# A change to a kernel

A Trainium2 kernel in raw Bass. Each change is traced through the code before it is run; then its result is given, and at the end why.

## The inputs

The reference program's inputs, by name, type and shape:

~~~text
L0_attn_x: float32 [2, 2048, 256]
L0_attn_Wq: float32 [256, 256]
L0_attn_Wk: float32 [256, 256]
L0_attn_Wv: float32 [256, 256]
L0_attn_Wu: float32 [256, 256]
L0_attn_Wo: float32 [256, 256]
L0_ffn_W_r: float32 [256, 256]
L0_ffn_W_k: float32 [256, 256]
L0_ffn_W_v: float32 [256, 256]
L0_ffn_mu_r: float32 [256]
L0_ffn_mu_k: float32 [256]
~~~

## The kernel

This version passes the check below. Parts that the changes do not touch are left out, as marked.

~~~python
from contextlib import ExitStack
import concourse.bass as bass
from concourse import mybir
F32 = mybir.dt.float32
F32R = mybir.dt.float32r
I32 = mybir.dt.int32
ALU = mybir.AluOpType
ACT = mybir.ActivationFunctionType
AX_X = mybir.AxisListType.X
P = 128
D = 256
HALVES = D // P
HEAD = 16
HEADS = D // HEAD
TILES = 4
BLOCK = TILES * P
ROW = TILES * D
BANK = 512
LN_EPS = 1e-5
NORM_EPS = 1e-12
RSQRT_MAGIC = 0x5F3759DF
STEP_SCALE = 0.375 ** 0.2
CUBIC_B = -2.2515998
CUBIC_C = 2.281366
HELD = 5
FFN_W = ("ffn_k", "ffn_r", "ffn_v")
ATT_W = ("k", "u", "q")
FFN = [(1, b) for b in range(8)] + [(2, b) for b in range(8)]
def macaron(nc, x, w_t, mu_r, mu_k, out):
    tokens = x.shape[0]
    batches, seq = 2, tokens // 2
    NB = tokens // BLOCK
    BB = seq // BLOCK
    assert x.shape[1] == D and NB == 8 and BB == 4
    with ExitStack() as ctx:
        def sb(name, shape, dt=F32):
            return ctx.enter_context(nc.sbuf_tensor(name, shape, dt))
        def sem(name):
            return ctx.enter_context(nc.semaphore(name))
# ... lines 40 to 42 left out
        raw_ffn = silu_u[:, 4 * ROW:4 * ROW + 2 * HALVES * D].rearrange("p (n c e) -> p n c e", n=2, c=HALVES)
        raw_att = q_store[:, 3 * ROW:3 * ROW + 3 * HALVES * D].rearrange("p (n c e) -> p n c e", n=3, c=HALVES)
        wv = sb("wv", [P, HALVES, D])
        ffn_hi = sb("ffn_hi", [P, 3, HALVES, D], F32R)
        ffn_lo = sb("ffn_lo", [P, 3, HALVES, D], F32R)
# ... lines 48 to 74 left out
        mix = sb("mix", [P, 2, HALVES, BLOCK])
        mix_k_hi = sb("mix_k_hi", [P, HALVES, BLOCK], F32R)
        mix_k_lo = sb("mix_k_lo", [P, HALVES, BLOCK], F32R)
        mix_r_hi = sb("mix_r_hi", [P, HALVES, BLOCK], F32R)
        mix_r_lo = sb("mix_r_lo", [P, HALVES, BLOCK], F32R)
        act_k = sb("act_k", [P, HALVES, BLOCK])
        act_hi = sb("act_hi", [P, HALVES, BLOCK], F32R)
        act_lo = sb("act_lo", [P, HALVES, BLOCK], F32R)
# ... lines 83 to 101 left out
        psK = ctx.enter_context(nc.psum_tensor("psK", [P, 2, BANK], F32))
        psRV = ctx.enter_context(nc.psum_tensor("psRV", [P, 2, BANK], F32))
        psA = ctx.enter_context(nc.psum_tensor("psA", [P, 2, BANK], F32))
        psX = ctx.enter_context(nc.psum_tensor("psX", [P, 2, BANK], F32))
        s_x0 = [sem(f"s_x0_{t}") for t in range(TILES)]
        s_x_in = [sem(f"s_x_in_{b}") for b in range(NB)]
        s_w_in = {name: sem(f"s_w_in_{name}") for name in (*FFN_W, *ATT_W, "v", "o")}
# ... lines 109 to 114 left out
        s_wmean = sem("s_wmean")
        s_wcen = sem("s_wcen")
        s_ffn_hi = sem("s_ffn_hi")
        s_ffn_lo = [sem(f"s_ffn_lo_{name}") for name in FFN_W]
# ... lines 119 to 128 left out
        s_mix = sem("s_mix")
        s_halo = sem("s_halo")
        s_hi_k = sem("s_hi_k")
        s_hi_r = sem("s_hi_r")
        s_lo_k = sem("s_lo_k")
        s_lo_r = sem("s_lo_r")
        s_k = sem("s_k")
        s_relu = sem("s_relu")
        s_act_hi = sem("s_act_hi")
        s_sq = sem("s_sq")
        s_act = sem("s_act")
        s_act_lo = sem("s_act_lo")
# ... lines 141 to 186 left out
        NEWTON_OPS = 8
        LAST = len(FFN) - 1
        PLAIN = 12
        def lows(n):
            return 2 * (n + 1) - 2 * (n >= PLAIN)
        def row(tile, block, start=0, n=ROW):
            return tile[:, block * ROW + start:block * ROW + start + n]
        def tile_row(tile, block, t):
            return row(tile, block, t * D, D)
        def q_half(a, m):
            return row(q_store, a % HELD, m * BLOCK, BLOCK)
        def added(n):
            stage, b = FFN[n]
            return (s_x1 if stage == 1 else s_x3), 2 * (b + 1)
        def mix_part(n, rk, h):
            return 4 * n + (2 * rk + h if n == 0 else 2 * h + rk) + 1
        xn_vector = {0: (0, 1, 2)}
        def normalized(n, t):
            vector = t in xn_vector.get(n, ())
            tiles = sorted((m, u) for m in range(n + 1) for u in range(TILES)
                           if (u in xn_vector.get(m, ())) == vector)
            return (s_xn0 if vector else s_xn), tiles.index((n, t)) + 1
        def prev_part(n, rk, h):
            return mix_part(n, rk, h) + n + 1
        def gate_of(n):
            if n > NB and n % 2:
                return k_tok[:].rearrange("p (g t) d -> p g (t d)", g=2)
            return gate[:]
        def last_of(t):
            return (psA, psK)[t % 2][:, t // 2, 0:D]
        def mean_of(name):
            bank, half = {"k": (0, 0), "u": (1, 0), "q": (1, 1), "v": (0, 1)}[name]
            return psX[:, bank, half * D:(half + 1) * D]
        def by_head(ap):
            return ap.rearrange("p (g e) -> p g e", e=HEAD)
        def norm_half(engine, g):
            tiles = by_head(gout[:, 2 * g:2 * g + 2, :].rearrange("p t d -> p (t d)"))
            n = heads // 2
            return engine.tensor_tensor(
                tiles, tiles, head_rn[:, g * n:(g + 1) * n].unsqueeze(2).to_broadcast([P, n, HEAD]), ALU.mult)
        block = ctx.enter_context(nc.Block())
        def raw_of(i):
            return raw_ffn_v[:] if FFN_W[i] == "ffn_v" else raw_ffn[:, i, :, :]
        def weight_rows(name):
            return w_t[name].rearrange("(c p) e -> p c e", p=P)
        @block.sync
        def _(sp):
            def load_x(b):
                sp.dma_start(row(xs, b).rearrange("p (t d) -> p t d", t=TILES),
                             x[b * BLOCK:(b + 1) * BLOCK, :].rearrange("(t p) d -> p t d", p=P)
                             ).then_inc(s_x_in[b], 16)
            def store_x(b):
                sp.wait_ge(s_x3, 2 * (b + 1))
                sp.dma_start(out[b * BLOCK:(b + 1) * BLOCK, :].rearrange("(t p) d -> p t d", p=P),
                             row(xs, b).rearrange("p (t d) -> p t d", t=TILES)).then_inc(s_out, 16)
            for t in (0, 1):
                sp.dma_start(tile_row(xs, 0, t), x[t * P:(t + 1) * P, :]).then_inc(s_x0[t], 16)
            sp.dma_start(raw_ffn[:, 0, :, :], weight_rows("ffn_k")).then_inc(s_w_in["ffn_k"], 16)
            sp.dma_start(raw_att[:, 0, :, :], weight_rows("k")).then_inc(s_w_in["k"], 16)
            load_x(1)
            sp.dma_start(raw_ffn[:, 1, :, :], weight_rows("ffn_r")).then_inc(s_w_in["ffn_r"], 16)
            sp.dma_start(raw_ffn_v[:], weight_rows("ffn_v")).then_inc(s_w_in["ffn_v"], 16)
            for n in (1, 2):
                sp.dma_start(raw_att[:, n, :, :], weight_rows(ATT_W[n])).then_inc(s_w_in[ATT_W[n]], 16)
            sp.dma_start(wv[:], weight_rows("v")).then_inc(s_w_in["v"], 16)
            load_x(2)
            sp.dma_start(wo[:], weight_rows("o")).then_inc(s_w_in["o"], 16)
            for b in range(3, NB):
                load_x(b)
            for b in range(NB - 1):
                store_x(b)
            for t in range(TILES):
                sp.wait_ge(s_x3_last, t + 1)
                sp.dma_start(out[(NB - 1) * BLOCK + t * P:(NB - 1) * BLOCK + (t + 1) * P, :],
                             tile_row(xs, NB - 1, t)).then_inc(s_out, 16)
            sp.wait_ge(s_out, 16 * (NB - 1 + TILES))
        @block.gpsimd
        def _(pool):
            nc.gpsimd.memset(ident[:], 0.0).then_inc(s_const, 1)
            nc.gpsimd.memset(head_mask[:], 1.0 / HEAD).then_inc(s_const, 1)
            nc.gpsimd.memset(minus_half[:], -0.5).then_inc(s_const, 1)
            nc.gpsimd.memset(mean_w[:], 1.0 / D).then_inc(s_const, 1)
            pool.wait_ge(s_const, 4)
            nc.gpsimd.affine_select(out=ident[:], in_=ident[:], compare_op=ALU.not_equal, fill=1.0, base=0,
                                    pattern=[[-1, P]], channel_multiplier=1).then_inc(s_const, 1)
            mask = by_head(head_mask[:])
            nc.gpsimd.affine_select(out=mask, in_=mask, compare_op=ALU.is_ge, fill=0.0, base=0,
                                    pattern=[[-HEAD, P // HEAD], [0, HEAD]],
                                    channel_multiplier=1).then_inc(s_const, 1)
            pool.wait_ge(s_const, 6)
            nc.gpsimd.affine_select(out=mask, in_=mask, compare_op=ALU.is_ge, fill=0.0, base=HEAD - 1,
                                    pattern=[[HEAD, P // HEAD], [0, HEAD]],
                                    channel_multiplier=-1).then_inc(s_const, 1)
            def scales_a(n):
                pool.wait_ge(s_aggA, 4 * (n + 1))
                nc.gpsimd.tensor_scalar(var_epsA[:], meanvarA[:, :, 1], 1.0, LN_EPS, ALU.mult, ALU.add
                                        ).then_inc(s_mvA, 1)
                if n > 0:
                    for t in range(TILES):
                        pool.wait_ge(*normalized(n - 1, t))
                pool.wait_ge(s_mvA, n + 1)
                nc.gpsimd.tensor_tensor(rstdA[:], var_epsA[:], minus_half[:], ALU.pow).then_inc(s_lnA, 1)
                pool.wait_ge(s_lnA, 3 * n + 1)
                nc.gpsimd.tensor_tensor(mean_rstdA[:], meanvarA[:, :, 0], rstdA[:], ALU.mult).then_inc(s_lnA, 1)
                pool.wait_ge(s_lnA, 3 * n + 2)
                nc.gpsimd.tensor_scalar(shiftA[:], mean_rstdA[:], -1.0, 0.0, ALU.mult, ALU.add).then_inc(s_lnA, 1)
            def scales_b(a):
                pool.wait_ge(s_aggB, 4 * (a + 1))
                nc.gpsimd.tensor_scalar(var_epsB[:, a, :], meanvarB[:, :, 1], 1.0, LN_EPS, ALU.mult, ALU.add
                                        ).then_inc(s_mvB, 1)
                pool.wait_ge(s_mvB, a + 1)
                nc.gpsimd.tensor_tensor(rstdB[:, a, :], var_epsB[:, a, :], minus_half[:], ALU.pow).then_inc(s_lnB, 1)
                pool.wait_ge(s_lnB, 2 * a + 1)
                nc.gpsimd.tensor_tensor(rstd2B[:, a, :], rstdB[:, a, :], rstdB[:, a, :],
                                        ALU.mult).then_inc(s_lnB, 1)
            def k_low(n):
                for h in range(HALVES):
                    pool.wait_ge(s_hi_k, 2 * n + h + 1)
                    nc.gpsimd.tensor_tensor(mix_k_lo[:, h, :], mix[:, 0, h, :], mix_k_hi[:, h, :].bitcast(F32),
                                            ALU.subtract).then_inc(s_lo_k, 1)
            def r_low(n):
                for h in range(HALVES):
                    pool.wait_ge(s_hi_r, 2 * n + h + 1)
                    nc.gpsimd.tensor_tensor(mix_r_lo[:, h, :], mix[:, 1, h, :], mix_r_hi[:, h, :].bitcast(F32),
                                            ALU.subtract).then_inc(s_lo_r, 1)
            def act_squares(n):
                for h in range(HALVES):
                    pool.wait_ge(s_act_hi, 2 * n + h + 1)
                    nc.gpsimd.tensor_tensor(act_k[:, h, :], act_k[:, h, :], act_k[:, h, :],
                                            ALU.mult).then_inc(s_sq, 1)
            def act_low(n, squares=True):
                if squares:
                    act_squares(n)
                for h in range(HALVES):
                    pool.wait_ge(s_sq, 2 * n + h + 1)
                    nc.gpsimd.tensor_tensor(act_lo[:, h, :], act_k[:, h, :], act_hi[:, h, :].bitcast(F32),
                                            ALU.subtract).then_inc(s_act_lo, 1)
            def weights_low(which):
                for i in which:
                    pool.wait_ge(s_att_hi, i + 1)
                    nc.gpsimd.tensor_tensor(att_lo[:, :, i, :], raw_att[:, i, :, :],
                                            att_hi[:, :, i, :].bitcast(F32),
                                            ALU.subtract).then_inc(s_att_lo, 1)
            def x1_low(a):
                for g in range(2):
                    pool.wait_ge(s_x1hi, a)
                    nc.gpsimd.tensor_tensor(x1_lo[:, g * BANK:(g + 1) * BANK], row(xs, a, g * BANK, BANK),
                                            x1_hi[:, g * BANK:(g + 1) * BANK].bitcast(F32),
                                            ALU.subtract).then_inc(s_x1lo, 1)
            def kt_low(a):
                for g in range(2):
                    pool.wait_ge(s_kt_hi, 2 * (a - 1) + g + 1)
                    tiles = slice(2 * g, 2 * g + 2)
                    nc.gpsimd.tensor_tensor(k_lo[:, tiles, :], k_tok[:, tiles, :], k_hi[:, tiles, :].bitcast(F32),
                                            ALU.subtract).then_inc(s_kt_lo, 1)
            def norm_second(j):
                pool.wait_ge(s_rn, j + 1)
                pool.wait_ge(s_gu, 2 * j + 2)
                norm_half(nc.gpsimd, 1).then_inc(s_gn1, 1)
            def act_low2(n):
                for h in range(HALVES):
                    pool.wait_ge(s_act, 2 * (n - NB) + h + 1)
                    nc.gpsimd.tensor_tensor(act_lo[:, h, :], act_k[:, h, :], act_hi[:, h, :].bitcast(F32),
                                            ALU.subtract).then_inc(s_act_lo, 1)
            def add_ffn2(n):
                b = FFN[n][1]
                for g in range(2):
                    pool.wait_ge(s_gated, 2 * n + g + 1)
                    xb = row(xs, b, g * BANK, BANK)
                    nc.gpsimd.tensor_tensor(xb, xb, gate_of(n)[:, g, :], ALU.add).then_inc(s_x3, 1)
            scales_a(0)
            pool.wait_ge(s_ffn_hi, 1)
            pool.wait_ge(*normalized(0, 2))
            nc.gpsimd.tensor_tensor(ffn_lo[:, 0, :, :], raw_of(0), ffn_hi[:, 0, :, :].bitcast(F32),
                                    ALU.subtract).then_inc(s_ffn_lo[0], 1)
            scales_a(1)
            r_low(0)
            act_squares(0)
            scales_a(2)
            k_low(1)
            weights_low((0, 1, 2))
            scales_b(0)
            for i in range(1, 6):
                act_low(i)
                k_low(i + 1)
                if i > 1:
                    kt_low(i - 1)
                scales_a(i + 2)
                scales_b(i)
                x1_low(i)
                if i == 2:
                    pool.wait_ge(s_wo_hi, 1)
                    nc.gpsimd.tensor_tensor(wo_lo[:], wo[:], wo_hi[:].bitcast(F32), ALU.subtract).then_inc(s_wo_lo, 1)
            norm_second(0)
            act_low(6)
            k_low(7)
            kt_low(5)
# ... lines 384 to 415 left out
            k_low(15)
            pool.wait_ge(s_lo_r, 2 * len(FFN))
            add_ffn2(14)
        @block.scalar
        def _(act):
            for t in (2, 3):
                act.dma_start(tile_row(xs, 0, t), x[t * P:(t + 1) * P, :]).then_inc(s_x0[t], 16)
            for rk, given in enumerate((mu_k, mu_r)):
                act.dma_start(mu_rows[rk:rk + 1, :], given.rearrange("p h -> (p h)").unsqueeze(0)).then_inc(s_mu_in, 16)
            def ffn_weight_high(i):
                act.wait_ge(s_w_in[FFN_W[i]], 16)
                nc.scalar.activation(ffn_hi[:, i, :, :], raw_of(i), ACT.Identity).then_inc(s_ffn_hi, 1)
            def att_weight_high(i):
                act.wait_ge(s_wcen, i + 1)
                nc.scalar.activation(att_hi[:, :, i, :], raw_att[:, i, :, :],
                                     ACT.Identity).then_inc(s_att_hi, 1)
            def normalize(n, tiles=range(TILES)):
                b = FFN[n][1]
                act.wait_ge(s_lnA, 3 * (n + 1))
                if n > 0:
                    act.wait_ge(s_tA, 2 * n)
                for t in tiles:
                    if t in xn_vector.get(n, ()):
                        continue
                    nc.scalar.activation(xn[:, t, :], tile_row(xs, b, t), ACT.Identity,
                                         bias=shiftA[:, t:t + 1], scale=rstdA[:, t:t + 1]).then_inc(s_xn, 1)
            def first_column(n):
                stage, b = FFN[n]
                act.wait_ge(s_halo, n + 1)
                nc.scalar.activation(mix[:, :, :, 0], halo[:, 0 if b % BB == 0 else stage, :, :],
                                     ACT.Copy).then_inc(s_prev, 1)
            def previous_part(n, rk, h):
                act.wait_ge(s_tA, 2 * n + h + 1)
                nc.scalar.activation(mix[:, rk, h, 1:BLOCK], psA[:, h, 0:BLOCK - 1], ACT.Copy,
                                     scale=one_mu[:, rk, h:h + 1]).then_inc(s_prev, 1)
            def previous(n, halves=range(HALVES)):
                act.wait_ge(s_lo_k, 2 * n)
                act.wait_ge(s_lo_r, 2 * n)
                if 0 in halves:
                    first_column(n)
                for h in halves:
                    for rk in range(2):
                        previous_part(n, rk, h)
            def mix_high(n, rk, halves=range(HALVES)):
                hi, done, used = ((mix_k_hi, s_hi_k, s_k), (mix_r_hi, s_hi_r, s_r))[rk]
                if n > 0:
                    act.wait_ge(used, 2 * n)
                for h in halves:
                    act.wait_ge(s_mix, mix_part(n, rk, h))
                    nc.scalar.activation(hi[:, h, :], mix[:, rk, h, :], ACT.Identity).then_inc(done, 1)
            def activate_k(n, halves=range(HALVES)):
                for h in halves:
                    act.wait_ge(s_k, 2 * n + h + 1)
                    if n > 0 and h == 0:
                        act.wait_ge(s_act_lo, 2 * n)
                    nc.scalar.activation(act_k[:, h, :], psK[:, h, :], ACT.Relu).then_inc(s_relu, 1)
                    if n > 0 and h == 0:
                        act.wait_ge(s_v, 2 * n)
                    act.wait_ge(s_relu, 2 * n + h + 1)
                    nc.scalar.activation(act_hi[:, h, :], act_k[:, h, :], ACT.Square).then_inc(s_act_hi, 1)
            def activate_k2(n):
                for h in range(HALVES):
                    act.wait_ge(s_k, 2 * n + h + 1)
                    if h == 0:
                        act.wait_ge(s_act_lo, lows(n - 1))
                        act.wait_ge(s_v, 2 * n)
                    nc.scalar.activation(act_k[:, h, :], psK[:, h, :], ACT.Relu).then_inc(s_relu, 1)
                    act.wait_ge(s_relu, 2 * n + h + 1)
                    if n != PLAIN:
                        nc.scalar.activation(act_hi[:, h, :], act_k[:, h, :], ACT.Square).then_inc(s_act_hi, 1)
                        if n < PLAIN:
                            act.wait_ge(s_act_hi, lows(n - 1) + h + 1)
                    if n <= PLAIN:
                        nc.scalar.activation(act_k[:, h, :], act_k[:, h, :], ACT.Square).then_inc(s_act, 1)
            def sigmoid_r(n, g):
                act.wait_ge(s_r, 2 * n + g + 1)
                if n > 0 and g == 0 and n != NB + 1:
                    act.wait_ge(*added(n - 2 if n > NB else n - 1))
                nc.scalar.activation(gate_of(n)[:, g, :], psRV[:, g, :], ACT.Sigmoid).then_inc(s_gate, 1)
            def x2_high(a):
                for h in range(HALVES):
                    act.wait_ge(s_tB, 2 * a + h + 1)
                    if a > 0 and h == 0:
                        act.wait_ge(s_q, 2 * a)
                    nc.scalar.activation(x2_hi[:, h, :], psX[:, h, :], ACT.Identity).then_inc(s_x2hi, 1)
            def x1_high(a):
                act.wait_ge(s_x1, 2 * (a + 1))
                act.wait_ge(s_gt, a)
                nc.scalar.activation(x1_hi[:], row(xs, a), ACT.Identity).then_inc(s_x1hi, 1)
            def kt_high(a, g):
                act.wait_ge(s_kt, 4 * a + 2 * g + 2)
                tiles = slice(2 * g, 2 * g + 2)
                nc.scalar.activation(k_hi[:, tiles, :], k_tok[:, tiles, :], ACT.Identity).then_inc(s_kt_hi, 1)
# ... lines 509 to 523 left out
            def relu_q(a):
                for m in range(HALVES):
                    act.wait_ge(s_q, 2 * a + m + 1)
                    nc.scalar.activation(q_half(a, m), psX[:, m, :], ACT.Relu).then_inc(s_relu_q, 1)
            def square_heads(j):
                ps = psA if j < BB else psK
                for g in range(2):
                    act.wait_ge(s_o, 2 * j + g + 1)
                    if j > 0 and g == 0:
                        act.wait_ge(s_ss, 2 * j)
                    nc.scalar.activation(squares[:, g, :], ps[:, g, :], ACT.Square,
                                         scale=float(HEAD) ** -0.5).then_inc(s_squares, 1)
            def keep_g_rows(j):
                for h in range(HALVES):
                    act.wait_ge(s_tg, 2 * j + h + 1)
                    if j > 0 and h == 0:
                        act.wait_ge(s_wo, 2 * j)
                    nc.scalar.activation(g_hi[:, h, :], psX[:, h, :], ACT.Identity).then_inc(s_g, 1)
            act.wait_ge(s_zero, 1)
            nc.scalar.activation(warm[:], warm[:], ACT.Sigmoid)
            ffn_weight_high(0)
            normalize(0)
            first_column(0)
            act.wait_ge(s_one_mu, 1)
            for h in range(HALVES):
                previous_part(0, 0, h)
            for h in range(HALVES):
                mix_high(0, 0, (h,))
                previous_part(0, 1, h)
            ffn_weight_high(1)
            ffn_weight_high(2)
            activate_k(0, (0,))
            mix_high(0, 1)
            normalize(1)
            activate_k(0, (1,))
            previous(1)
            sigmoid_r(0, 0)
            sigmoid_r(0, 1)
            mix_high(1, 0)
            att_weight_high(0)
            mix_high(1, 1)
            normalize(2)
            att_weight_high(1)
            att_weight_high(2)
            def front(i, nxt, a):
                activate_k(i)
                if a is not None:
                    x2_high(a)
                if nxt is not None:
                    previous(nxt)
                sigmoid_r(i, 0)
                if nxt is not None:
                    mix_high(nxt, 0)
            for i in range(1, 7):
                front(i, i + 1, i - 1)
# ... lines 579 to 595 left out
                if i == 2:
                    act.wait_ge(s_w_in["o"], 16)
                    nc.scalar.activation(wo_hi[:], wo[:], ACT.Identity).then_inc(s_wo_hi, 1)
                relu_q(i - 1)
# ... lines 600 to 657 left out
            previous(15, (0,))
            sigmoid_r(14, 0)
            previous(15, (1,))
            sigmoid_r(14, 1)
            mix_high(15, 0)
            mix_high(15, 1)
            activate_k2(15)
            sigmoid_r(15, 0)
            sigmoid_r(15, 1)
        @block.vector
        def _(dve):
            nc.vector.memset(warm[:], 0.0).then_inc(s_zero, 1)
            nc.vector.memset(halo[:], 0.0).then_inc(s_halo, 1)
            def ffn_weight_low(i):
                dve.wait_ge(s_ffn_hi, i + 1)
                nc.vector.tensor_tensor(ffn_lo[:, i, :, :], raw_of(i), ffn_hi[:, i, :, :].bitcast(F32),
                                        ALU.subtract).then_inc(s_ffn_lo[i], 1)
            def center_weight(name, means):
                dve.wait_ge(s_wmean, means)
                w = wv[:] if name == "v" else raw_att[:, ATT_W.index(name)]
                nc.vector.tensor_tensor(w, w, mean_of(name).unsqueeze(1).to_broadcast([P, HALVES, D]),
                                        ALU.subtract).then_inc(s_wcen, 1)
            def bn_rows(n, tiles):
                stage, b = FFN[n]
                if n > 0 and 0 in tiles:
                    dve.wait_ge(s_aggA, 4 * n)
                if stage == 2:
                    dve.wait_ge(s_x2, 2 * (b + 1))
                elif b > 0:
                    dve.wait_ge(s_x_in[b], 16)
                for t in tiles:
                    if n == 0:
                        dve.wait_ge(s_x0[t], 16)
                    nc.vector.bn_stats(statsA[:, t, :], tile_row(xs, b, t)).then_inc(s_bnA, 1)
            def bn_all(n):
                if n > 0:
                    dve.wait_ge(s_lnA, 3 * n)
                for t in range(TILES):
                    dve.wait_ge(s_bnA, 4 * n + t + 1)
                    nc.vector.bn_aggr(meanvarA[:, t, :], statsA[:, t, :]).then_inc(s_aggA, 1)
            def stats_a(n):
                bn_rows(n, range(TILES))
                bn_all(n)
            def stats_b(a):
                dve.wait_ge(s_x1, 2 * (a + 1))
                if a > 0:
                    dve.wait_ge(s_mvB, a)
                for t in range(TILES):
                    nc.vector.bn_stats(statsB[:, t, :], tile_row(xs, a, t)).then_inc(s_bnB, 1)
                for t in range(TILES):
                    dve.wait_ge(s_bnB, 4 * a + t + 1)
                    nc.vector.bn_aggr(meanvarB[:, t, :], statsB[:, t, :]).then_inc(s_aggB, 1)
            def mix_one(n, rk, h):
                dve.wait_ge(s_prev, prev_part(n, rk if n == 0 else 1, h))
                m = mix[:, rk, h, :]
                nc.vector.scalar_tensor_tensor(out=m, in0=psA[:, h, :], scalar=mu[:, rk, h:h + 1], in1=m,
                                               op0=ALU.mult, op1=ALU.add).then_inc(s_mix, 1)
            def next_column(n):
                nc.vector.tensor_tensor(halo[:, FFN[n][0], :, :], one_mu[:],
                                        psA[:, :, BLOCK - 1].unsqueeze(1).to_broadcast([P, 2, HALVES]),
                                        ALU.mult).then_inc(s_halo, 1)
            def mix_current(n, halves=range(HALVES)):
                for h in halves:
                    for rk in range(2):
                        mix_one(n, rk, h)
                if HALVES - 1 in halves:
                    next_column(n)
            def r_low(n):
                for h in range(HALVES):
                    dve.wait_ge(s_hi_r, 2 * n + h + 1)
                    nc.vector.tensor_tensor(mix_r_lo[:, h, :], mix[:, 1, h, :], mix_r_hi[:, h, :].bitcast(F32),
                                            ALU.subtract).then_inc(s_lo_r, 1)
            def act_low2(n):
                for h in range(HALVES):
                    dve.wait_ge(s_act_hi, lows(n - 1) + h + 1)
                    nc.vector.scalar_tensor_tensor(out=psK[:, h, :], in0=psK[:, h, :], scalar=0.0, in1=act_k[:, h, :],
                                                   op0=ALU.max, op1=ALU.mult).then_inc(s_act, 1)
                    dve.wait_ge(s_act, 2 * (n - NB) + h + 1)
                    nc.vector.tensor_tensor(act_lo[:, h, :], psK[:, h, :], act_hi[:, h, :].bitcast(F32),
                                            ALU.subtract).then_inc(s_act_lo, 1)
            def gate_ffn(n, g):
                dve.wait_ge(s_v, 2 * n + g + 1)
                nc.vector.scalar_tensor_tensor(out=gate_of(n)[:, g, :], in0=psRV[:, g, :], scalar=0.5, in1=gate_of(n)[:, g, :],
                                               op0=ALU.mult, op1=ALU.mult).then_inc(s_gated, 1)
            def add_ffn1(n, g):
                b = FFN[n][1]
                dve.wait_ge(s_gated, 2 * n + g + 1)
                xb = row(xs, b, g * BANK, BANK)
                nc.vector.tensor_tensor(xb, xb, gate_of(n)[:, g, :], ALU.add).then_inc(s_x1, 1)
            def x2_low(a):
                for h in range(HALVES):
                    dve.wait_ge(s_x2hi, 2 * a + h + 1)
                    nc.vector.tensor_tensor(x2_lo[:, h, :], psX[:, h, :], x2_hi[:, h, :].bitcast(F32),
                                            ALU.subtract).then_inc(s_x2lo, 1)
            def silu(a, t):
                dve.wait_ge(s_sig, 4 * a + t + 1)
                su = tile_row(silu_u, a % HELD, t)
                nc.vector.scalar_tensor_tensor(out=su, in0=(psX, psK)[t // 2][:, t % 2, D:2 * D],
                                               scalar=rstdB[:, a, t:t + 1], in1=su, op0=ALU.mult,
                                               op1=ALU.mult).then_inc(s_silu, 1)
            def g_low(j):
                for h in range(HALVES):
                    dve.wait_ge(s_g, 2 * j + h + 1)
                    nc.vector.tensor_tensor(g_lo[:, h, :], psX[:, h, :], g_hi[:, h, :].bitcast(F32),
                                            ALU.subtract).then_inc(s_g_lo, 1)
            def keep_g(a):
                dve.wait_ge(s_gt, a + 1)
# ... lines 765 to 772 left out
            def mask_kv(batch):
                dve.wait_ge(s_kv, batch + 1)
                nc.vector.tensor_tensor(kv_bd[:, batch, :, :],
                                        (psA, psRV)[batch][:, 1, 0:D].rearrange("p (h e) -> p h e", h=HALVES),
                                        head_mask[:].unsqueeze(1).to_broadcast([P, HALVES, P]),
                                        ALU.mult).then_inc(s_kvbd, 1)
            def gate_heads(j):
                ps = psA if j < BB else psK
                for g in range(2):
                    dve.wait_ge(s_squares, 2 * j + g + 1)
                    if j > 0 and g == 0:
                        dve.wait_ge(s_tg, 2 * j)
                    nc.vector.tensor_tensor(gout[:, 2 * g:2 * g + 2, :].rearrange("p t d -> p (t d)"), ps[:, g, :],
                                            row(silu_u, j % HELD, g * BANK, BANK), ALU.mult).then_inc(s_gu, 1)
# ... lines 787 to 793 left out
                def then(ins):
                    step[0] += 1
                    ins.then_inc(s_newton, 1)
                    dve.wait_ge(s_newton, j * NEWTON_OPS + step[0])
# ... lines 798 to 819 left out
            def add_attention(j):
                for g in range(2):
                    dve.wait_ge(s_wo, 2 * j + g + 1)
                    xb = row(xs, j, g * BANK, BANK)
                    nc.vector.tensor_tensor(xb, xb, psX[:, g, :], ALU.add).then_inc(s_x2, 1)
            def finish_last():
                for t in range(TILES):
# ... lines 827 to 833 left out
                    nc.vector.tensor_tensor(xb, xb, gated, ALU.add).then_inc(s_x3_last, 1)
            def normalize_some(n):
                dve.wait_ge(s_lnA, 3 * n + 1)
                if n > 0:
                    dve.wait_ge(s_tA, 2 * n)
                for t in xn_vector[n]:
                    nc.vector.tensor_scalar(xn[:, t, :], tile_row(xs, FFN[n][1], t), meanvarA[:, t, 0:1],
                                            rstdA[:, t:t + 1], ALU.subtract, ALU.mult).then_inc(s_xn0, 1)
            stats_a(0)
            normalize_some(0)
            dve.wait_ge(s_mu_t, 1)
            nc.vector.tensor_copy(mu[:].rearrange("p r h -> p h r"),
                                  psK[:, 0, 0:2 * HALVES].rearrange("p (h r) -> p h r", r=2)).then_inc(s_mu, 1)
            dve.wait_ge(s_mu, 1)
            nc.vector.tensor_scalar(one_mu[:], mu[:], -1.0, 1.0, ALU.mult, ALU.add).then_inc(s_one_mu, 1)
            for h in range(HALVES):
                mix_one(0, 0, h)
            for h in range(HALVES):
                dve.wait_ge(s_hi_k, h + 1)
                nc.vector.tensor_tensor(mix_k_lo[:, h, :], mix[:, 0, h, :], mix_k_hi[:, h, :].bitcast(F32),
                                        ALU.subtract).then_inc(s_lo_k, 1)
                bn_rows(1, ((0,), (1, 2, 3))[h])
            bn_all(1)
            for h in range(HALVES):
                mix_one(0, 1, h)
            next_column(0)
            ffn_weight_low(1)
            center_weight("k", 1)
            stats_a(2)
            ffn_weight_low(2)
            def act_low_first(h):
                dve.wait_ge(s_sq, h + 1)
                nc.vector.tensor_tensor(act_lo[:, h, :], act_k[:, h, :], act_hi[:, h, :].bitcast(F32),
                                        ALU.subtract).then_inc(s_act_lo, 1)
            act_low_first(0)
            act_low_first(1)
            mix_current(1)
            center_weight("u", 3)
            center_weight("q", 3)
            center_weight("v", 4)
            gate_ffn(0, 0)
            add_ffn1(0, 0)
            r_low(1)
            gate_ffn(0, 1)
            add_ffn1(0, 1)
            stats_b(0)
            def projections(a):
                for t in range(TILES):
                    silu(a, t)
            for i in range(1, 7):
                if 1 < i <= 5:
                    stats_a(i + 2)
                x2_low(i - 1)
                mix_current(i + 1)
                if i == 1:
                    stats_a(3)
                projections(i - 1)
                if i == 6:
# ... lines 892 to 965 left out
            for g in range(2):
                dve.wait_ge(s_gate, 2 * LAST + g + 1)
            finish_last()
        @block.tensor
        def _(pe):
            def product(dst, a_hi, a_lo, b_hi, b_lo, start, stop):
                nc.tensor.matmul(dst, a_hi, b_hi, start=start, stop=False)
                nc.tensor.matmul(dst, a_hi, b_lo, start=False, stop=False)
                return nc.tensor.matmul(dst, a_lo, b_hi, start=False, stop=stop)
            def tok(t):
                return slice(t * P, (t + 1) * P)
            def transpose_a(n, free=()):
                if n > 0:
                    pe.wait_ge(s_halo, n + 1)
                for s, v in free:
                    pe.wait_ge(s, v)
                for h in range(HALVES):
                    for t in range(TILES):
                        if h == 0:
                            pe.wait_ge(*normalized(n, t))
                        last = nc.tensor.transpose(psA[:, h, tok(t)], xn[:, t, h * P:(h + 1) * P], ident[:])
                    last.then_inc(s_tA, 1)
            def ffn_k(n, free=()):
                for s, v in free:
                    pe.wait_ge(s, v)
                def part(m, c):
                    if m == 0:
                        pe.wait_ge(s_hi_k, 2 * n + c + 1)
                        pe.wait_ge(s_lo_k, 2 * n + c + 1)
                    last = product(psK[:, m, :], ffn_hi[:, 0, c, tok(m)], ffn_lo[:, 0, c, tok(m)],
                                   mix_k_hi[:, c, :], mix_k_lo[:, c, :], c == 0, c == HALVES - 1)
                    if c == HALVES - 1:
                        last.then_inc(s_k, 1)
                if n in (0, 14, LAST):
                    for c in range(HALVES):
                        for m in range(HALVES):
                            part(m, c)
                else:
                    for m in range(HALVES):
                        for c in range(HALVES):
                            part(m, c)
            def ffn_r(n):
                pe.wait_ge(s_hi_r, 2 * n + 2)
                pe.wait_ge(s_lo_r, 2 * n + 2)
                if n > 0:
                    pe.wait_ge(s_gated, 2 * n)
                for t in range(TILES):
                    for c in range(HALVES):
                        last = product(psRV[:, t // 2, (t % 2) * D:(t % 2 + 1) * D], mix_r_hi[:, c, tok(t)],
                                       mix_r_lo[:, c, tok(t)], ffn_hi[:, 1, c, :], ffn_lo[:, 1, c, :],
                                       c == 0, c == HALVES - 1)
                    if t % 2:
                        last.then_inc(s_r, 1)
            def ffn_v(n):
                if n == LAST:
                    pe.wait_ge(s_halo, n + 2)
                for t in range(TILES):
                    dst = psRV[:, t // 2, (t % 2) * D:(t % 2 + 1) * D]
                    if n == LAST:
                        dst = last_of(t)
                    elif t % 2 == 0:
                        pe.wait_ge(s_gate, 2 * n + t // 2 + 1)
                    for c in range(HALVES):
                        if t == 0:
                            if n == PLAIN:
                                pe.wait_ge(s_act, 2 * (n - NB) + c + 1)
                            else:
                                pe.wait_ge(s_act_lo, lows(n - 1) + c + 1)
                        if n == PLAIN:
                            last = nc.tensor.matmul(dst, act_k[:, c, tok(t)], raw_ffn_v[:, c, :],
                                                    start=(c == 0), stop=(c == HALVES - 1))
                            continue
                        last = product(dst, act_hi[:, c, tok(t)], act_lo[:, c, tok(t)], ffn_hi[:, 2, c, :],
                                       ffn_lo[:, 2, c, :], c == 0, c == HALVES - 1)
                    if n == LAST:
                        last.then_inc(s_f_last, 1)
                    elif t % 2:
                        last.then_inc(s_v, 1)
            def transpose_b(a):
                for h in range(HALVES):
                    if a > 0:
                        pe.wait_ge(s_relu_q, 2 * a - 1 + h)
                    for t in range(TILES):
                        if h == 0 and t % 2 == 0:
                            pe.wait_ge(s_x1, 2 * a + t // 2 + 1)
                        last = nc.tensor.transpose(psX[:, h, tok(t)], row(xs, a, t * D + h * P, P), ident[:])
                    last.then_inc(s_tB, 1)
# ... lines 1053 to 1086 left out
            def kv(batch, free):
                for s, v in free:
                    pe.wait_ge(s, v)
                pe.wait_ge(s_gacc, BB * (batch + 1))
                for h in range(HALVES):
                    for c in range(HALVES):
                        last = nc.tensor.matmul((psA, psRV)[batch][:, 1, h * P:(h + 1) * P], g_acc[:, c, h * P:(h + 1) * P],
                                                wv[:, c, h * P:(h + 1) * P], start=(c == 0), stop=(c == HALVES - 1))
                last.then_inc(s_kv, 1)
            def q_of(a, freed):
                s, v = freed
                for m in range(HALVES):
                    pe.wait_ge(s, v - 1 + m)
                    for c in range(HALVES):
                        last = product(psX[:, m, :], att_hi[:, c, 2, tok(m)], att_lo[:, c, 2, tok(m)],
                                       x2_hi[:, c, :], x2_lo[:, c, :], c == 0, c == HALVES - 1)
                    last.then_inc(s_q, 1)
# ... lines 1104 to 1126 left out
            def project_out(j):
                pe.wait_ge(s_wo_lo, 1)
                pe.wait_ge(s_g_lo, 2 * j + 2)
                for t in range(TILES):
                    dst = psX[:, t // 2, (t % 2) * D:(t % 2 + 1) * D]
                    for c in range(HALVES):
                        last = product(dst, g_hi[:, c, tok(t)], g_lo[:, c, tok(t)], wo_hi[:, c, :],
                                       wo_lo[:, c, :], c == 0, c == HALVES - 1)
                    if t % 2:
                        last.then_inc(s_wo, 1)
            def weight_mean(name):
                pe.wait_ge(s_w_in[name], 16)
                if name == "v":
                    pe.wait_ge(s_wcen, 1)
                w = wv[:] if name == "v" else raw_att[:, ATT_W.index(name)]
                for c in range(HALVES):
                    last = nc.tensor.matmul(mean_of(name), mean_w[:], w[:, c, :],
                                            start=(c == 0), stop=(c == HALVES - 1))
                last.then_inc(s_wmean, 1)
            def keep_clock_up(n):
                for _ in range(n):
                    nc.tensor.transpose(psRV[:, 0, 0:P], ident[:], ident[:])
            pe.wait_ge(s_const, 7)
            keep_clock_up(26)
            pe.wait_ge(s_mu_in, 32)
            for h in range(HALVES):
                last = nc.tensor.transpose(psK[:, 0, 2 * h:2 * h + 2],
                                           mu_rows[:].rearrange("r (p h) -> r h p", h=HALVES)[:, h, :], ident[0:2, 0:2])
            last.then_inc(s_mu_t, 1)
            transpose_a(0)
            keep_clock_up(4)
            weight_mean("k")
            pe.wait_ge(s_ffn_lo[0], 1)
            ffn_k(0)
            weight_mean("u")
            weight_mean("q")
            transpose_a(1)
            pe.wait_ge(s_ffn_lo[1], 1)
            ffn_r(0)
            weight_mean("v")
            pe.wait_ge(s_ffn_lo[2], 1)
            ffn_v(0)
            ffn_k(1, [(s_relu, 2)])
            transpose_a(2)
            pe.wait_ge(s_wcen, 4)
            transpose_b(0)
            ffn_r(1)
            pe.wait_ge(s_att_lo, 3)
            k_and_u(0)
            ffn_v(1)
            gram(0)
            q_of(0, (s_silu, 2))
            for i in range(2, 5):
                ffn_k(i, [(s_gacc, i - 1)])
                transpose_a(i + 1)
                transpose_b(i - 1)
# ... lines 1183 to 1255 left out
_W = {"ffn_k": "L0_ffn_W_k", "ffn_r": "L0_ffn_W_r", "ffn_v": "L0_ffn_W_v", "k": "L0_attn_Wk",
      "v": "L0_attn_Wv", "u": "L0_attn_Wu", "q": "L0_attn_Wq", "o": "L0_attn_Wo"}
def kernel(**inputs):
# ... lines 1259 to 1268 left out
    def dram(name):
        return nc.dram_tensor(name, arrays[name].shape, F32, kind="ExternalInput").ap()
    out = nc.dram_tensor("out_dram", arrays["x_dram"].shape, F32, kind="ExternalOutput").ap()
# ... lines 1272 to 1276 left out
~~~

## The check

Each version is built for the chip and then run in the instruction-level simulator with its race detector on. The run must end, and the outputs must be finite and agree with the reference within bounds. A version can fail by a data race, a semaphore race, a deadlock, NaN or inf, wrong values, a read of memory that it has not written, or a refusal by the build. The simulator fills memory that was never written with NaN and refuses most reads of bytes that still belong to an earlier tile. The race detector takes semaphore waits and drains, with what follows from them, as order. Queue order serves between TensorE's matmuls and transposes, except in the row-tile case below; on another engine it does not order a compute instruction's write after an earlier compute instruction's read, whatever the distance. It also counts as data races, when nothing orders them, two engines on one PSUM bank and 32-partition quadrant, reads included; two matmuls from different row tiles of one tiling mode into one bank and quadrant; and two Pool instructions in which different Q7 cores both read or both write the same 16 partitions, the cores being counted from each operand's start partition. A wait on an engine's compute instruction covers its earlier compute instructions. Most reads of SBUF or PSUM bytes last written under another tensor's name are refused, padding included.

## Change 1, to the kernel above

~~~diff
--- before.py
+++ after.py
@@ -200,12 +200,15 @@
             return (s_x1 if stage == 1 else s_x3), 2 * (b + 1)
         def mix_part(n, rk, h):
             return 4 * n + (2 * rk + h if n == 0 else 2 * h + rk) + 1
-        xn_vector = {0: (0, 1, 2)}
+        xn_vector = {0: (0, 1, 2), 1: (0, 1, 2, 3)}
         def normalized(n, t):
             vector = t in xn_vector.get(n, ())
             tiles = sorted((m, u) for m in range(n + 1) for u in range(TILES)
                            if (u in xn_vector.get(m, ())) == vector)
             return (s_xn0 if vector else s_xn), tiles.index((n, t)) + 1
+        def k_parts(n):
+            return 2 * (n - 1)
+        HIGH_ORDER = (1, 2, 0)
         def prev_part(n, rk, h):
             return mix_part(n, rk, h) + n + 1
         def gate_of(n):
@@ -215,7 +218,7 @@
         def last_of(t):
             return (psA, psK)[t % 2][:, t // 2, 0:D]
         def mean_of(name):
-            bank, half = {"k": (0, 0), "u": (1, 0), "q": (1, 1), "v": (0, 1)}[name]
+            bank, half = {"k": (0, 0), "u": (0, 1), "q": (1, 0), "v": (1, 1)}[name]
             return psX[:, bank, half * D:(half + 1) * D]
         def by_head(ap):
             return ap.rearrange("p (g e) -> p g e", e=HEAD)
@@ -242,12 +245,12 @@
             for t in (0, 1):
                 sp.dma_start(tile_row(xs, 0, t), x[t * P:(t + 1) * P, :]).then_inc(s_x0[t], 16)
             sp.dma_start(raw_ffn[:, 0, :, :], weight_rows("ffn_k")).then_inc(s_w_in["ffn_k"], 16)
-            sp.dma_start(raw_att[:, 0, :, :], weight_rows("k")).then_inc(s_w_in["k"], 16)
             load_x(1)
             sp.dma_start(raw_ffn[:, 1, :, :], weight_rows("ffn_r")).then_inc(s_w_in["ffn_r"], 16)
+            sp.dma_start(raw_att[:, 0, :, :], weight_rows("k")).then_inc(s_w_in["k"], 16)
+            sp.dma_start(raw_att[:, 1, :, :], weight_rows("u")).then_inc(s_w_in["u"], 16)
             sp.dma_start(raw_ffn_v[:], weight_rows("ffn_v")).then_inc(s_w_in["ffn_v"], 16)
-            for n in (1, 2):
-                sp.dma_start(raw_att[:, n, :, :], weight_rows(ATT_W[n])).then_inc(s_w_in[ATT_W[n]], 16)
+            sp.dma_start(raw_att[:, 2, :, :], weight_rows("q")).then_inc(s_w_in["q"], 16)
             sp.dma_start(wv[:], weight_rows("v")).then_inc(s_w_in["v"], 16)
             load_x(2)
             sp.dma_start(wo[:], weight_rows("o")).then_inc(s_w_in["o"], 16)
@@ -301,7 +304,7 @@
                                         ALU.mult).then_inc(s_lnB, 1)
             def k_low(n):
                 for h in range(HALVES):
-                    pool.wait_ge(s_hi_k, 2 * n + h + 1)
+                    pool.wait_ge(s_hi_k, k_parts(n) + h + 1)
                     nc.gpsimd.tensor_tensor(mix_k_lo[:, h, :], mix[:, 0, h, :], mix_k_hi[:, h, :].bitcast(F32),
                                             ALU.subtract).then_inc(s_lo_k, 1)
             def r_low(n):
@@ -355,15 +358,14 @@
                     xb = row(xs, b, g * BANK, BANK)
                     nc.gpsimd.tensor_tensor(xb, xb, gate_of(n)[:, g, :], ALU.add).then_inc(s_x3, 1)
             scales_a(0)
+            pool.wait_ge(*normalized(0, 2))
             pool.wait_ge(s_ffn_hi, 1)
-            pool.wait_ge(*normalized(0, 2))
-            nc.gpsimd.tensor_tensor(ffn_lo[:, 0, :, :], raw_of(0), ffn_hi[:, 0, :, :].bitcast(F32),
-                                    ALU.subtract).then_inc(s_ffn_lo[0], 1)
+            nc.gpsimd.tensor_tensor(ffn_lo[:, 1, :, :], raw_of(1), ffn_hi[:, 1, :, :].bitcast(F32),
+                                    ALU.subtract).then_inc(s_ffn_lo[1], 1)
             scales_a(1)
-            r_low(0)
-            act_squares(0)
+            act_low(0)
+            k_low(1)
             scales_a(2)
-            k_low(1)
             weights_low((0, 1, 2))
             scales_b(0)
             for i in range(1, 6):
@@ -449,7 +451,10 @@
                 nc.scalar.activation(mix[:, rk, h, 1:BLOCK], psA[:, h, 0:BLOCK - 1], ACT.Copy,
                                      scale=one_mu[:, rk, h:h + 1]).then_inc(s_prev, 1)
             def previous(n, halves=range(HALVES)):
-                act.wait_ge(s_lo_k, 2 * n)
+                if n == 1:
+                    act.wait_ge(s_k, 2)
+                else:
+                    act.wait_ge(s_lo_k, k_parts(n))
                 act.wait_ge(s_lo_r, 2 * n)
                 if 0 in halves:
                     first_column(n)
@@ -541,29 +546,28 @@
                     nc.scalar.activation(g_hi[:, h, :], psX[:, h, :], ACT.Identity).then_inc(s_g, 1)
             act.wait_ge(s_zero, 1)
             nc.scalar.activation(warm[:], warm[:], ACT.Sigmoid)
-            ffn_weight_high(0)
             normalize(0)
             first_column(0)
+            ffn_weight_high(1)
             act.wait_ge(s_one_mu, 1)
             for h in range(HALVES):
                 previous_part(0, 0, h)
             for h in range(HALVES):
-                mix_high(0, 0, (h,))
+                act.wait_ge(s_mix, mix_part(0, 0, h))
                 previous_part(0, 1, h)
-            ffn_weight_high(1)
             ffn_weight_high(2)
-            activate_k(0, (0,))
             mix_high(0, 1)
-            normalize(1)
-            activate_k(0, (1,))
-            previous(1)
+            activate_k(0)
+            previous(1, (0,))
             sigmoid_r(0, 0)
+            previous(1, (1,))
             sigmoid_r(0, 1)
             mix_high(1, 0)
+            ffn_weight_high(0)
+            mix_high(1, 1)
             att_weight_high(0)
-            mix_high(1, 1)
+            att_weight_high(1)
             normalize(2)
-            att_weight_high(1)
             att_weight_high(2)
             def front(i, nxt, a):
                 activate_k(i)
@@ -669,7 +673,7 @@
             nc.vector.memset(warm[:], 0.0).then_inc(s_zero, 1)
             nc.vector.memset(halo[:], 0.0).then_inc(s_halo, 1)
             def ffn_weight_low(i):
-                dve.wait_ge(s_ffn_hi, i + 1)
+                dve.wait_ge(s_ffn_hi, HIGH_ORDER.index(i) + 1)
                 nc.vector.tensor_tensor(ffn_lo[:, i, :, :], raw_of(i), ffn_hi[:, i, :, :].bitcast(F32),
                                         ALU.subtract).then_inc(s_ffn_lo[i], 1)
             def center_weight(name, means):
@@ -840,42 +844,32 @@
                     nc.vector.tensor_scalar(xn[:, t, :], tile_row(xs, FFN[n][1], t), meanvarA[:, t, 0:1],
                                             rstdA[:, t:t + 1], ALU.subtract, ALU.mult).then_inc(s_xn0, 1)
             stats_a(0)
-            normalize_some(0)
             dve.wait_ge(s_mu_t, 1)
             nc.vector.tensor_copy(mu[:].rearrange("p r h -> p h r"),
                                   psK[:, 0, 0:2 * HALVES].rearrange("p (h r) -> p h r", r=2)).then_inc(s_mu, 1)
             dve.wait_ge(s_mu, 1)
             nc.vector.tensor_scalar(one_mu[:], mu[:], -1.0, 1.0, ALU.mult, ALU.add).then_inc(s_one_mu, 1)
-            for h in range(HALVES):
-                mix_one(0, 0, h)
-            for h in range(HALVES):
-                dve.wait_ge(s_hi_k, h + 1)
-                nc.vector.tensor_tensor(mix_k_lo[:, h, :], mix[:, 0, h, :], mix_k_hi[:, h, :].bitcast(F32),
-                                        ALU.subtract).then_inc(s_lo_k, 1)
-                bn_rows(1, ((0,), (1, 2, 3))[h])
-            bn_all(1)
-            for h in range(HALVES):
-                mix_one(0, 1, h)
+            normalize_some(0)
+            stats_a(1)
+            for rk in range(2):
+                for h in range(HALVES):
+                    mix_one(0, rk, h)
             next_column(0)
-            ffn_weight_low(1)
-            center_weight("k", 1)
+            normalize_some(1)
+            r_low(0)
+            center_weight("k", 2)
+            center_weight("u", 2)
+            ffn_weight_low(2)
+            mix_current(1)
             stats_a(2)
-            ffn_weight_low(2)
-            def act_low_first(h):
-                dve.wait_ge(s_sq, h + 1)
-                nc.vector.tensor_tensor(act_lo[:, h, :], act_k[:, h, :], act_hi[:, h, :].bitcast(F32),
-                                        ALU.subtract).then_inc(s_act_lo, 1)
-            act_low_first(0)
-            act_low_first(1)
-            mix_current(1)
-            center_weight("u", 3)
-            center_weight("q", 3)
-            center_weight("v", 4)
+            ffn_weight_low(0)
             gate_ffn(0, 0)
             add_ffn1(0, 0)
-            r_low(1)
             gate_ffn(0, 1)
             add_ffn1(0, 1)
+            center_weight("q", 4)
+            center_weight("v", 4)
+            r_low(1)
             stats_b(0)
             def projections(a):
                 for t in range(TILES):
@@ -990,13 +984,22 @@
                     pe.wait_ge(s, v)
                 def part(m, c):
                     if m == 0:
-                        pe.wait_ge(s_hi_k, 2 * n + c + 1)
-                        pe.wait_ge(s_lo_k, 2 * n + c + 1)
+                        pe.wait_ge(s_hi_k, k_parts(n) + c + 1)
+                        pe.wait_ge(s_lo_k, k_parts(n) + c + 1)
                     last = product(psK[:, m, :], ffn_hi[:, 0, c, tok(m)], ffn_lo[:, 0, c, tok(m)],
                                    mix_k_hi[:, c, :], mix_k_lo[:, c, :], c == 0, c == HALVES - 1)
                     if c == HALVES - 1:
                         last.then_inc(s_k, 1)
-                if n in (0, 14, LAST):
+                if n == 0:
+                    pe.wait_ge(s_w_in["ffn_k"], 16)
+                    for m in range(HALVES):
+                        for c in range(HALVES):
+                            if m == 0:
+                                pe.wait_ge(s_mix, mix_part(0, 0, c))
+                            last = nc.tensor.matmul(psK[:, m, :], raw_ffn[:, 0, c, tok(m)], mix[:, 0, c, :],
+                                                    start=(c == 0), stop=(c == HALVES - 1))
+                        last.then_inc(s_k, 1)
+                elif n in (14, LAST):
                     for c in range(HALVES):
                         for m in range(HALVES):
                             part(m, c)
@@ -1136,8 +1139,6 @@
                         last.then_inc(s_wo, 1)
             def weight_mean(name):
                 pe.wait_ge(s_w_in[name], 16)
-                if name == "v":
-                    pe.wait_ge(s_wcen, 1)
                 w = wv[:] if name == "v" else raw_att[:, ATT_W.index(name)]
                 for c in range(HALVES):
                     last = nc.tensor.matmul(mean_of(name), mean_w[:], w[:, c, :],
@@ -1147,25 +1148,25 @@
                 for _ in range(n):
                     nc.tensor.transpose(psRV[:, 0, 0:P], ident[:], ident[:])
             pe.wait_ge(s_const, 7)
-            keep_clock_up(26)
+            keep_clock_up(24)
             pe.wait_ge(s_mu_in, 32)
             for h in range(HALVES):
                 last = nc.tensor.transpose(psK[:, 0, 2 * h:2 * h + 2],
                                            mu_rows[:].rearrange("r (p h) -> r h p", h=HALVES)[:, h, :], ident[0:2, 0:2])
             last.then_inc(s_mu_t, 1)
+            keep_clock_up(6)
             transpose_a(0)
-            keep_clock_up(4)
             weight_mean("k")
-            pe.wait_ge(s_ffn_lo[0], 1)
+            weight_mean("u")
             ffn_k(0)
-            weight_mean("u")
-            weight_mean("q")
             transpose_a(1)
             pe.wait_ge(s_ffn_lo[1], 1)
             ffn_r(0)
-            weight_mean("v")
+            weight_mean("q")
             pe.wait_ge(s_ffn_lo[2], 1)
             ffn_v(0)
+            weight_mean("v")
+            pe.wait_ge(s_ffn_lo[0], 1)
             ffn_k(1, [(s_relu, 2)])
             transpose_a(2)
             pe.wait_ge(s_wcen, 4)
~~~

### Trace

1. The hunks, in order.
 - `xn_vector` gains block 1, so all its tiles count on `s_xn0`. `k_parts` and `HIGH_ORDER` are new.
 - `mean_of`: k and u go to psX bank 0, q and v to bank 1.
 - SP: weight loads reordered, with the same semaphores.
 - Pool: `k_low` waits by `k_parts`; Pool makes `ffn_lo[1]`; `act_low(0)` and `k_low(1)` precede `scales_a(2)`; `r_low(0)` goes.
 - ACT: `previous(1)` waits `s_k`; ACT start order is rewritten, without `mix_high(0, 0)` and `normalize(1)`.
 - DVE: `HIGH_ORDER` in the low wait; start order rewritten.
 - PE: `ffn_k(0)` becomes plain fp32; `k_parts` elsewhere; `weight_mean` loses its `s_wcen` wait; start order rewritten.

2. Normalization counts. `normalized(1, t)`: vector tiles are (0,0),(0,1),(0,2),(1,0)…(1,3), giving `s_xn0` 4 to 7. DVE increments 3 in `normalize_some(0)` and 4 in `normalize_some(1)`. `normalized(2, 0)` counts (0,3),(2,0) on `s_xn`, giving 2; ACT increments once in `normalize(0)` and then in `normalize(2)`. Later blocks follow by formula. In `scales_a(2)` the write of rstdA waits `s_xn0` up to 7, so `normalize_some(1)` has read it.

3. Does DVE overwrite meanvarA while `normalize_some(0)` may still be reading it? `stats_a(1)` now follows directly, and queue order does not order a write after a read there. `bn_all(1)` runs `dve.wait_ge(s_bnA, 4 * n + t + 1)`, which is 5 for t=0. That increment comes from the bn_stats after `normalize_some(0)` on DVE, and a wait on an instruction covers earlier ones. Pool's reads are covered by `s_lnA` 3. statsA rewriting waits `s_aggA` 4. The same pair, `s_bnA` 9 and `s_lnA` 6, stands between `normalize_some(1)` and `bn_all(2)`. Ordered.

4. xn itself: `normalize_some(1)` waits `s_tA` 2, so PE has transposed block 0. `normalize(2)` on ACT waits `s_tA` 4.

5. psA during block 0. ACT's `previous_part(0, 0, 0)` reads bank 0 and raises `s_prev` to 2 (`first_column` gave 1). `mix_one(0, 0, 0)` waits `prev_part` = 1+0+1 = 2. For h=1 it waits 3. ACT then waits `s_mix` 1 before reading bank 0 again, and 2 before bank 1. DVE's `mix_one(0, 1, 0)` waits 4 and `mix_one(0, 1, 1)` 5. The PSUM page of the Trainium skill says two engines on one bank and quadrant collide even when both read. Here each reader of a bank waits for the other, and the new `act.wait_ge(s_mix, mix_part(0, 0, h))` replaces the order that `mix_high` gave. `next_column(0)` reads both banks after `s_prev` 5, and `transpose_a(1)` waits `s_halo` 2.

6. `ffn_k(0)`: `nc.tensor.matmul(psK[:, m, :], raw_ffn[:, 0, c, tok(m)], mix[:, 0, c, :], …)`. Both operands are F32, lhsT is [128,128], rhs [128,512], output one bank. raw_ffn is filled under `s_w_in["ffn_k"]`, waited on. mix[:, 0, c] waits `s_mix` 1 and 2, from in-place writes that follow column 0 and the scaled previous part. Did DVE finish reading mu in psK bank 0? `s_mix` 1 is a DVE increment after that copy, so yes. `s_k` reaches 1 and 2 at the two banks' ends, so ACT reads bank 0 while PE writes bank 1.

7. Reuse of mix. `previous(1)` waits `s_k` 2, so PE has read mix[:, 0], and `s_lo_r` 2, so DVE's `r_low(0)` has read mix[:, 1] after ACT's `mix_high(0, 1)`. For n=2 it waits `s_lo_k` `k_parts(2)` = 2, which is `k_low(1)` complete.

8. Counts of `s_hi_k` and `s_lo_k`. `mix_high(1, 0)` makes 1 and 2; `k_low(1)` waits 0+h+1. `ffn_k(1)` waits 1 and 2 on both. For n=2, `mix_high` makes 3 and 4, and `k_low(2)` waits 3 and 4; for n=15 the waits are 29 and 30 out of 30. mix_k_hi rewriting still waits `s_k` 2n, which holds since `ffn_k(0)` gives 2. `s_lo_k` is now incremented by Pool alone.

9. Block 1 `s_prev`: 5, then `first_column(1)` 6, h0 7 and 8, h1 9 and 10. `prev_part(1, 1, 0)` = 6+2 = 8 and h=1 gives 10. The sigmoid between the halves changes neither.

10. Means. `weight_mean("u")` with start=True clears bits in bank 0 but not the finished k data. `center_weight("k", 2)` reads bank 0 only after both, while q is written to bank 1. `center_weight("q", 4)` reads bank 1 after v. Is the dropped `s_wcen` wait missed? It guarded v's write beside k's read in one bank; those are now in different banks. `transpose_b(0)` still follows `s_wcen` 4. `s_wcen` order remains k, u, q, v, matching `att_weight_high(i)`.

11. Weight halves. ACT's order is 1, 2, 0, agreeing with `HIGH_ORDER`: Pool waits 1 for `ffn_lo[1]`, DVE waits 2 for `ffn_lo[2]` and 3 for `ffn_lo[0]`. PE waits each before `ffn_r(0)`, `ffn_v(0)` and `ffn_k(1)`. Single producers, single increments.

12. `act_low(0)` on Pool: act_k is squared after `s_act_hi`, so ACT's read for act_hi is over; act_lo follows `s_sq`. `ffn_v(0)` waits `lows(-1)+c+1` = 1, 2. `r_low(1)` waits `s_hi_r` 3, which follows `s_r` 2, so `ffn_r(0)` has read mix_r_lo.

13. Is there a cycle?
 - Pool needs `s_xn0` 3 and `s_ffn_hi` 1. DVE reaches `normalize_some(0)` after mu, which PE transposes before any xn; ACT's `ffn_weight_high(1)` needs only its DMA.
 - DVE's `normalize_some(1)` needs `s_lnA` 4: Pool's `scales_a(1)` needs `s_aggA` 8, already issued, and `s_xn` 1.
 - PE's `transpose_a(1)` gets 7; `ffn_r(0)` needs `r_low(0)`, fed by `mix_high(0, 1)`, whose `s_mix` 3 and 4 come earlier on DVE.
 - ACT's `activate_k(0)` needs `s_k`, then `previous(1, (0,))` needs `s_tA` 3, then `sigmoid_r(0, 0)` needs `ffn_r(0)`. None waits for `previous(1, (1,))`.
 - `ffn_v(0)` needs Pool's `act_low(0)`, `ffn_lo[2]` (DVE after `s_wmean` 2) and `s_gate` 1 and 2. Its `s_v` frees DVE's gates; `weight_mean("v")` follows on PE, then centers q and v.
 - `ffn_weight_low(0)` waits `s_ffn_hi` 3, after `mix_high(1, 0)`, whose `s_mix` 7 is DVE's earlier `mix_current(1)`.
 - `normalize(2)` needs `scales_a(2)`: Pool's preceding `k_low(1)` needs `mix_high(1, 0)`, earlier on ACT, and `stats_a(2)` sits before DVE's gates. `weights_low` finds `att_hi` 3 after center q. Nothing closes on itself.

14. psRV: the six extra transposes write bank 0 on PE before `ffn_r(0)`; no reader exists yet.

15. The left-out parts of k_and_u, sigmoid_u, gram helpers and kernel are not judged; the printed later counts fit. The riskiest new access is `bn_all(1)` overwriting meanvarA just after `normalize_some(0)`, closed by the wait on `s_bnA` 5. Plain fp32 in block 0 replaces a split product and should not lose accuracy. The forecast is a pass, with the remaining doubt in lines not printed.

Verdict before the run: it passes the check (chance of passing: 88 in 100).

### Result

The version passed the check.

## Why change 1 passed

A near version failed with a data race:

~~~text
PsumBankConflict: PSUM bank conflict (core 0): DVE READ(psX) and the earlier PE WRITE(psX) both use PSUM bank 7, partitions 0-31, and nothing orders them: the earlier instruction is PE instruction #82 and engine DVE is only synchronized with PE instructions through #48.
Prior Instruction I-2870 :  PE Matmult out=[dt.float32@psX_set+768:[[1024, 128], [1, 256]]] in=[dt.float32@q_store_set+4352:[[5120, 128], [1, 256]], dt.float32@mean_w_set:[[128, 128], [1, 128]]] start_tensor_calc=False stop_tensor_calc=True tile_size=(128, 128) tile_position=(0, 0)  update:S[s_wmean]++1
[cut]
~~~

From that version to this one (the hunks that bear on the fault; 4 others are left out):

~~~diff
--- before.py
+++ after.py
@@ -219,5 +219,5 @@
             return (psA, psK)[t % 2][:, t // 2, 0:D]
         def mean_of(name):
-            bank, half = {"k": (0, 0), "u": (1, 0), "q": (1, 1), "v": (0, 1)}[name]
+            bank, half = {"k": (0, 0), "u": (0, 1), "q": (1, 0), "v": (1, 1)}[name]
             return psX[:, bank, half * D:(half + 1) * D]
         def by_head(ap):
@@ -855,23 +856,17 @@
                     mix_one(0, rk, h)
             next_column(0)
+            normalize_some(1)
             r_low(0)
-            normalize_some(1)
-            def act_low_first(h):
-                dve.wait_ge(s_sq, h + 1)
-                nc.vector.tensor_tensor(act_lo[:, h, :], act_k[:, h, :], act_hi[:, h, :].bitcast(F32),
-                                        ALU.subtract).then_inc(s_act_lo, 1)
-            center_weight("k", 1)
+            center_weight("k", 2)
+            center_weight("u", 2)
             ffn_weight_low(2)
-            act_low_first(0)
-            act_low_first(1)
+            mix_current(1)
             stats_a(2)
-            center_weight("u", 2)
-            mix_current(1)
             ffn_weight_low(0)
-            center_weight("q", 3)
             gate_ffn(0, 0)
             add_ffn1(0, 0)
             gate_ffn(0, 1)
             add_ffn1(0, 1)
+            center_weight("q", 4)
             center_weight("v", 4)
             r_low(1)
@@ -1145,6 +1140,4 @@
             def weight_mean(name):
                 pe.wait_ge(s_w_in[name], 16)
-                if name == "v":
-                    pe.wait_ge(s_wcen, 1)
                 w = wv[:] if name == "v" else raw_att[:, ATT_W.index(name)]
                 for c in range(HALVES):
~~~

The place where this most easily breaks is psX during the weight means. `center_weight("u", 2)` starts once PE has finished the k and u means, while PE goes on to `weight_mean("q")` and `weight_mean("v")`. The PSUM page and the message agree on the deciding rule: two engines may not use one bank and quadrant at once unless something orders them, even at disjoint columns.

The line that keeps it right is `{"k": (0, 0), "u": (0, 1), "q": (1, 0), "v": (1, 1)}`. DVE reads k and u in bank 0 while PE writes q and v into bank 1, and `center_weight("q", 4)` and `center_weight("v", 4)` read bank 1 only after all four means.

The near version had u at (1, 0) and q at (1, 1). Its message shows the PE write at `psX_set+768`, the q half, from `q_store_set+4352` (3072 + 2 × 512 + 256, the q weight at c=1). The DVE read is likely that of `center_weight("u", 2)`, since the message does not name the DVE instruction.

In the first kernel `center_weight("u", 3)` waited for q, and the `s_wcen` 1 wait kept v's write behind k's read. The new pairing makes that removed wait unnecessary.

On a chip. No chip run of this version is shown, and a pass in the simulator leaves that open.

The trace in hindsight. The forecast was right. Step 10 decided it: it pairs k with u and q with v by bank, reads each bank only after both its means, and explains the dropped `s_wcen` wait.

Step 14's "six extra transposes" is false: 24 + 6 equals the former 26 + 4, so the total stays 30.

Step 15 ranks `bn_all(1)` over meanvarA as the riskiest access; the near run shows the mean banks were where a race appeared.

Step 8's "incremented by Pool alone" rests partly on left-out DVE lines. The pass settles, for the simulator, the doubts about those lines and about fp32 accuracy in block 0.

To carry over. When PSUM halves are reassigned or a wait count is lowered, list for each bank which engine still writes its other half while one half is read, and check that a wait covers every write into that bank.
